# A change to a kernel

A Trainium2 kernel in raw Bass. Each change is traced through the code before it is run; then its result is given, and at the end why.

## The inputs

From the reference program:

~~~python
kernel_name = 'mk_gnn_ffn_d2_gnn_r16_b7a4e7'
~~~

The reference program's inputs, by name, type and shape:

~~~text
x: float32 [6250, 256]
src: int32 [100000]
dst: int32 [100000]
edge_attr_64: float32 [100000, 64]
L0_gnn_W_fc: float32 [256, 256]
L0_gnn_W_e: float32 [64, 256]
L0_gnn_attn_h: float32 [8, 32]
L0_gnn_attn_e: float32 [8, 32]
L0_gnn_attn_t: float32 [8, 32]
L0_gnn_bias: float32 [8, 32]
L0_ffn_sW1: float32 [256, 256]
L0_ffn_sb1: float32 [256]
L0_ffn_sW2: float32 [256, 128]
L0_ffn_sb2: float32 [128]
L0_ffn_sW3: float32 [128, 256]
L0_ffn_sb3: float32 [256]
L0_ffn_eW1: float32 [4, 256, 128]
L0_ffn_eb1: float32 [4, 128]
L0_ffn_eW2: float32 [4, 128, 64]
L0_ffn_eb2: float32 [4, 64]
L0_ffn_eW3: float32 [4, 64, 256]
L0_ffn_eb3: float32 [4, 256]
L0_ffn_gW: float32 [256, 4]
L0_ffn_gb: float32 [4]
L1_gnn_W_src: float32 [256, 256]
L1_gnn_gamma: float32 [256]
L1_gnn_beta: float32 [256]
L1_ffn_router_w: float32 [32, 256]
L1_ffn_router_b: float32 [32]
L1_ffn_W1: float32 [32, 256, 64]
L1_ffn_b1: float32 [32, 64]
L1_ffn_W2: float32 [32, 64, 256]
L1_ffn_b2: float32 [32, 256]
~~~

## The kernel

This version passes the check below. Parts that the changes do not touch are left out, as marked.

~~~python
from contextlib import ExitStack, contextmanager
import concourse.bass as bass
from concourse import mybir
fp32 = mybir.dt.float32
bf16 = mybir.dt.bfloat16
i32 = mybir.dt.int32
u32 = mybir.dt.uint32
ALU = mybir.AluOpType
ACT = mybir.ActivationFunctionType
AX = mybir.AxisListType
P = 125
N, E, D = 6250, 100000, 256
NT = N // P
EP = 128
ES = 784
EA = EP * ES
EF = E // ES
EL = E - EF * ES
KD = D // 128
# ... lines 20 to 24 left out
NR = N + 2 + EP
QB = 112
UT = 16
# ... lines 28 to 31 left out
LOW = -1.0e30
# ... lines 33 to 35 left out
ds = bass.ds
PARTS = (slice(0, 112), slice(112, P))
def hold(eng, sem, value, pace):
    eng.wait_ge(sem, value)
    eng.sem_inc(pace, 1)
# ... lines 41 to 54 left out
def program(nc, x, src, dst, edge_attr, W_fc, W_e, attn_h, attn_e, attn_t, bias, sW1, sb1, sW2, sb2, sW3, sb3,
            eW1, eb1, eW2, eb2, eW3, eb3, gW, gb, W_src, gamma, beta, router_w, router_b, W1, b1, W2, b2, out):
    ctx = ExitStack()
    def dram(name, shape, dt=fp32):
        return nc.dram_tensor(name, shape, dt, kind="Internal").ap()
    FT = dram("ft_rows", (N, D + H0))
    ETD = dram("et_rows", (N, H0))
    STARTD = dram("et_at_starts", (EA, H0))
    PRED = dram("score_parts", (EA, H0))
    CONTD = dram("edge_goes_on", (EA,))
    RANKD = dram("edge_rank", (EA,))
# ... lines 66 to 68 left out
    with ctx:
        def sb(stack, name, shape, dt=fp32):
            return stack.enter_context(nc.sbuf_tensor(name, shape, dt))
        def ps(stack, name, shape, dt=fp32):
            return stack.enter_context(nc.psum_tensor(name, shape, dt))
# ... lines 74 to 77 left out
        def gather_sem(name):
            return ctx.enter_context(nc.semaphore(name))
        @contextmanager
        def phase():
            with ExitStack() as stack:
                current.append((stack, []))
                yield
                with nc.Block() as block:
                    @block.sync
                    def _(sp):
                        for one in current[-1][1]:
                            sp.sem_clear(one)
# ... lines 90 to 92 left out
        sem.gather = lambda name, n=1: [gather_sem(f"{name}{k}") for k in range(n)]
        pace = {e: ctx.enter_context(nc.semaphore(f"pace_{e}")) for e in ("pe", "act", "dve", "pool", "sp")}
        MEAN = sb(ctx, "MEAN", [P, NT])
        RSTD = sb(ctx, "RSTD", [P, NT])
        ST = sb(ctx, "ST", [P, NT * 6])
        ident = sb(ctx, "ident", [128, 128])
        iota = sb(ctx, "iota", [128, 128])
        below = sb(ctx, "below", [128, 128])
        ones = sb(ctx, "ones", [1, 128])
        epsc = sb(ctx, "epsc", [128, 1])
        DEG = sb(ctx, "DEG", [P, NT])
        RDEG = sb(ctx, "RDEG", [P, NT])
        FIRSTI = sb(ctx, "FIRSTI", [P, NT], i32)
        RANKI = sb(ctx, "RANKI", [P, NT], i32)
# ... lines 107 to 112 stand in the diff
            X = sb(s, "X0", [P, NT * D])
            constants(nc, sem, ident, iota, below, ones, epsc)
# ... lines 115 to 124 stand in the diff
            add_attention(nc, sb, sem, sems, pace, x, RSUMD, RANKI, bias, X, ST)
            norm_stats(nc, sb, sem, "b", X, ST, MEAN, RSTD, epsc)
            gated_experts(nc, sb, ps, sem, sems, pace, sW1, sb1, sW2, sb2, sW3, sb3, eW1, eb1, eW2, eb2, eW3, eb3,
                          gW, gb, X, ST, MEAN, RSTD, ident, ones)
        with phase(), ExitStack() as s:
# ... lines 130 to 133 left out
            ACC = sb(s, "ACC1", [128, KD * NR])
            sum_segments(nc, sb, ps, sem, sems, pace, "b", XND, iota, SRCT, RELT, BASEI, ACC)
            rank_rows(nc, sb, ps, sem, sems, pace, "b", ident, W_src, ACC, RSUMD)
        M1 = sb(ctx, "M1", [128, KD, NE * EH])
        M2 = sb(ctx, "M2", [EH + 1, NE, D])
        with phase():
            mean_layer(nc, sb, ps, sem, sems, pace, RSUMD, RANKI, RDEG, gamma, beta, W1, W2, b2, M1, M2, X, ST, MEAN, RSTD,
                       ident, epsc)
        PAY = sb(ctx, "PAY", [P, NT, PW])
        POSI = sb(ctx, "POSI", [P, NT], i32)
        TE1 = sb(ctx, "TE1", [1, TL], i32)
        TE2 = sb(ctx, "TE2", [1, TL], i32)
        with phase():
            norm_stats(nc, sb, sem, "d", X, ST, MEAN, RSTD, epsc)
            route_tokens(nc, sb, ps, sem, sems, router_w, router_b, X, MEAN, RSTD, ident, iota, below, ones, PAY, POSI, TE1, TE2)
            expert_tiles(nc, sb, ps, sem, sems, SORTD, PAY, POSI, TE1, TE2, M1, b1, M2, ident, out)
def constants(nc, sem, ident, iota, below, ones, epsc):
    set0 = sem("const_set")
    with nc.Block() as block:
        @block.gpsimd
        def _(pool):
            nc.gpsimd.memset(ident[:, :], 0.0).then_inc(set0, 1)
# ... lines 156 to 165 left out
def norm_stats(nc, sb, sem, tag, X, ST, MEAN, RSTD, epsc, rows=False):
    stats_done, sd_done = sem(f"stats_done_{tag}"), sem(f"sd_done_{tag}")
    with ExitStack() as s:
        MV = sb(s, f"MV{tag}", [P, NT, 2])
        SD = sb(s, f"SD{tag}", [P, NT])
        with nc.Block() as block:
# ... lines 172 to 185 left out
            def _(act):
                act.wait_ge(stats_done, 1)
                nc.scalar.activation(SD[:, :], MV[:, :, 1], ACT.Sqrt, bias=epsc[0:P, :]).then_inc(sd_done, 1)
def row_stats(nc, ST, X, i):
    nc.vector.bn_stats(ST[:, ds(i * 6, 6)], X[:, ds(i * D, D)])
def embed_nodes(nc, sb, ps, sem, sems, pace, x, W_fc, attn_h, attn_t, X, ST, MEAN, RSTD, ident, epsc, FT, ETD):
    x_in, w_in = sem("x_in"), sem("w_in")
    with ExitStack() as s:
# ... lines 194 to 230 left out
        with nc.Block() as block:
# ... lines 232 to 241 left out
            def _(pe):
                pe.sem_inc(xn_free, 2)
# ... lines 244 to 249 left out
                def rest(g, k, more):
# ... lines 251 to 253 left out
                    pe.sem_inc(xn_free, 1)
# ... lines 255 to 263 left out
            def _(act):
                act.sem_inc(row_ready, 2)
                def copy(g, k):
                    hold(act, t_ready, g + 1, pace["act"])
                    nc.scalar.activation(xnT[k][:, :], pT[k][:, 0:GT * KD * P], ACT.Copy).then_inc(xT_ready, 1)
                def rest(g, k, more):
# ... lines 270 to 273 left out
                    nc.scalar.activation(row[k][:, 0, :], pF[k][0][0:P, 0:WX], ACT.Copy)
                    nc.scalar.activation(row[k][:, 1, :], pF[k][1][0:P, 0:WX], ACT.Copy).then_inc(row_ready, 1)
                alternate(act, NGR, copy, rest)
            @block.sync
            def _(sp):
                for k in range(2):
                    sp.sem_inc(stored[k], 32)
# ... lines 281 to 283 left out
                        sp.dma_start(to[:, ds(g * GT, GT), :], row[k][:, :, a:b]).then_inc(stored[k], 16)
                alternate(sp, NGR, lambda g, k: None, store)
# ... lines 286 to 292 stand in the diff
        V = sb(s, "V", [EP, ES * H0])
        F = sb(s, "F", [EP, ES * H0])
# ... lines 295 to 297 left out
        with ExitStack() as t:
            QI = sb(t, "QI", [QB, ES // QB, EP], i32)
            QF = sb(t, "QF", [QB, ES // QB, EP])
# ... lines 301 to 316 left out
            with nc.Block() as block:
                @block.sync
                def _(sp):
# ... lines 320 to 329 left out
                    sp.dma_start(DXI[1:EP, 0:1], dv[:, ES - 1:ES], allow_slow_non_contiguous=True).then_inc(ld, 16)
                    sp.dma_start(DXI[0:EF - 1, ES + 1:ES + 2], dv[1:EF, 0:1], allow_slow_non_contiguous=True).then_inc(ld, 16)
                    sp.dma_start(DXI[EF - 1:EF, ES + 1:ES + 2], dl[:, 0:1]).then_inc(ld, 16)
                    sp.dma_start(QI[:, 0:NB, :], src[0:NB * QB * EP].rearrange("(b q p) -> q b p", q=QB, p=EP)).then_inc(ld, 16)
# ... lines 334 to 338 left out
                    sp.dma_start(STARTD.rearrange("(p j) h -> p (j h)", j=ES), F[:, :]).then_inc(zero_in, 16)
                    sp.wait_ge(zero_in, 16)
                @block.vector
                def _(dve):
# ... lines 343 to 368 left out
                    for b in range(ES // QB):
                        dve.wait_ge(qt, b + 1)
                        nc.vector.tensor_copy(SRCT[:, b * QB:(b + 1) * QB], pQ[0:EP, 0:QB]).then_inc(qc, 1)
                @block.tensor
                def _(pe):
                    pe.wait_ge(prep, 2)
                    for b in range(ES // QB):
                        if b:
                            pe.wait_ge(qc, b)
                        nc.tensor.transpose(pQ[0:EP, 0:QB], QF[:, b, :], ident[0:QB, 0:QB]).then_inc(qt, 1)
# ... lines 379 to 381 left out
            hot, hot_free = sems("hot", 2), sems("hot_free", 2)
            ev = edge_attr[0:EF * ES, :].rearrange("(p j) d -> p (j d)", j=ES)
            el = edge_attr[EF * ES:E, :].rearrange("(o j) d -> o (j d)", o=1)
            with nc.Block() as block:
                @block.sync
                def _(sp):
                    for c in range(NCH):
# ... lines 389 to 394 left out
                        else:
                            sp.sem_inc(e_in[k], 16)
                @block.tensor
                def _(pe):
                    for k in range(2):
                        pe.sem_inc(e_free[k], 1)
                        pe.sem_inc(hot_free[k], 1)
                        pe.sem_inc(sc_free[k], 1)
                    nc.tensor.matmul(pH[0:P, 0:NT], ZB[:, 0:P], ZB[:, 0:NT], start=True, stop=False,
                                     skip_group_check=True)
                    def chunk(g, k):
# ... lines 406 to 417 left out
                        pe.sem_inc(e_free[k], 1)
# ... lines 419 to 430 left out
                def _(act):
                    def chunk(g, k):
                        hold(act, tr[k], g + 1, pace["act"])
                        nc.scalar.activation(eT[k][:, 0:4 * EP], pE[k][:, 0:4 * EP], ACT.Copy)
                        nc.scalar.activation(eT[k][:, 4 * EP:8 * EP], pX[k][:, 0:4 * EP], ACT.Copy).then_inc(cp[k], 1)
                        hold(act, sc[k], g + 1, pace["act"])
                        nc.scalar.activation(V[:, ds((g * 2 + k) * (C * H0), C * H0)], pS[k][:, 0:C * H0],
                                             ACT.Copy).then_inc(sc_free[k], 1)
# ... lines 439 to 443 left out
                def _(dve):
                    def chunk(g, k):
# ... lines 446 to 451 left out
                        last.then_inc(hot[k], 1)
# ... lines 453 to 461 left out
            with nc.Block() as block:
                @block.vector
                def _(dve):
# ... lines 465 to 481 left out
                    for n, to in enumerate((FIRSTI, RANKI)):
# ... lines 483 to 489 left out
        with ExitStack() as t:
# ... lines 491 to 494 left out
            C0 = sb(t, "C0", [EP, H0])
            OFF = sb(t, "OFF", [EP, 1])
# ... lines 497 to 502 stand in the diff
            in_, c0_in, v_done, out_ = sem("starts_in"), sem.gather("c0_in")[0], sem("parts_done"), sem("parts_out")
            c_done, rtot, rpre, rk_done = sem("cont_done"), sem("rank_totals"), sem("rank_prefix"), sem("ranks_done")
            rk_out, rq_in, rq_done, rt, rtc = (sem("ranks_out"), sem("ranks_in"), sem("ranks_rel"), sem("ranks_T"),
# ... lines 506 to 508 left out
            with nc.Block() as block:
                @block.gpsimd
                def _(pool):
                    pool.dma_start(ETS[:, :], ETD.rearrange("(p i) h -> p (i h)", i=NT)).then_inc(et_in, 16)
                    pool.wait_ge(et_in, 16)
                    for i in range(NT):
                        pool.indirect_dma_start(STARTD[:, :], bass.IndirectOffsetOnAxis(ap=FIRSTI[:, i:i + 1], axis=0),
                                                ETS[:, i * H0:(i + 1) * H0], None,
                                                bounds_check=EA - 1, oob_is_err=False).then_inc(st, 16)
                    pool.indirect_dma_start(C0[:, :], None, ETD[:, :],
                                            bass.IndirectOffsetOnAxis(ap=DXI[:, 1:2], axis=0)).then_inc(c0_in, 16)
                @block.sync
                def _(sp):
                    sp.wait_ge(c_done, 1)
                    sp.dma_start(CONTD.rearrange("(p j) -> p j", j=ES), CONT[:, :]).then_inc(out_, 16)
                    sp.wait_ge(rk_done, 1)
                    sp.dma_start(RANKD.rearrange("(p j) -> p j", j=ES), RK[:, :]).then_inc(rk_out, 16)
                    sp.wait_ge(rk_out, 16)
# ... lines 527 to 532 stand in the diff
                    sp.dma_start(PRED.rearrange("(p j) h -> p (j h)", j=ES), V[:, :]).then_inc(out_, 16)
                    sp.wait_ge(out_, 32)
                @block.tensor
                def _(pe):
                    pe.wait_ge(rtot, 1)
                    nc.tensor.matmul(pR[0][:, 0:1], below[:, :], TOTR[:, :], start=True, stop=True).then_inc(rpre, 1)
                    for b in range(ES // QB):
# ... lines 540 to 550 stand in the diff
                    nc.vector.tensor_tensor_scan(RK[:, :], ONE[:, :], RK[:, :], 0.0, ALU.mult, ALU.add)
                    dve.drain()
                    nc.vector.tensor_copy(TOTR[:, :], RK[:, ES - 1:ES]).then_inc(rtot, 1)
                    dve.wait_ge(rpre, 1)
# ... lines 555 to 561 stand in the diff
                    for b in range(ES // QB):
                        last = nc.vector.tensor_scalar(RQ[:, b, :], RQ[:, b, :], OFFQ[:, b:b + 1], None, ALU.subtract)
# ... lines 564 to 584 stand in the diff
        SC = sb(s, "SCT", [EP, H0, UT])
        CT = sb(s, "CTU", [128, EP + 1])
        PEN = sb(s, "PENU", [128, EP + 1])
# ... lines 588 to 594 left out
        Q = sb(s, "Qends", [128, 7, UT])
        QS = sb(s, "QS", [H0, 7 * UT])
        MR = sb(s, "MR", [H0, UT + 1])
# ... lines 598 to 605 stand in the diff
        BU1 = sb(s, "BU1", [128, 1])
        WP = sb(s, "WP", [H0, UT + 1])
        AL = [sb(s, f"AL{k}", [128, 2, KD, UT]) for k in range(SL)]
# ... lines 609 to 612 left out
        NBK = 4
        pA = [ps(s, f"apA{m}", [128, 512]) for m in range(NBK)]
        MQ, SQ, FQ, GQ, CQ, PQ, WQ = range(7)
        ld, sel, sel2 = sem("parts_in"), sem("sel_set"), sem("sel_T")
        with nc.Block() as block:
            @block.sync
            def _(sp):
                cv = CONTD.rearrange("(c m j) -> m c j", m=UT, j=EP)
# ... lines 621 to 624 left out
            def _(pool):
                for one in (HSEL, HSELT):
                    nc.gpsimd.memset(one[:, :], 1.0).then_inc(sel, 1)
# ... lines 628 to 630 left out
                for one, pat, base, mul in ((HSEL, [[-UT, H0]], 0, 1), (HSEL, [[UT, H0]], UT - 1, -1),
                                            (HSELT, [[1, 128]], 0, -UT), (HSELT, [[-1, 128]], UT - 1, UT)):
                    nc.gpsimd.affine_select(out=one[:, :], in_=one[:, :], compare_op=ALU.is_ge, fill=0.0,
# ... lines 634 to 641 left out
                nc.gpsimd.iota(BU[:, :], pattern=[[-1, UT]], base=0, channel_multiplier=1,
                               allow_small_or_imprecise_dtypes=True).then_inc(sel2, 1)
            @block.vector
            def _(dve):
                nc.vector.memset(CONTU[:, NCH * EP:NCH * EP + 1], 0.0)
                nc.vector.memset(ACC[:, :], 0.0)
# ... lines 648 to 654 stand in the diff
                nc.vector.memset(TR[:, :], 1.0)
                dve.wait_ge(sel2, 1)
                dve.drain()
                for h in range(H0):
                    nc.vector.scalar_tensor_tensor(MSEL[:, :], BU[:, :], float(h * UT), MSEL[:, :], ALU.is_equal, ALU.add)
                    dve.drain()
                nc.vector.tensor_copy(pL[0:EP, 256:256 + EP], iota[0:EP, 0:EP])
# ... lines 662 to 666 left out
        g_in, pre_in = sem.gather("arows", SL), sems("pre_in", SL)
# ... lines 668 to 673 left out
        hot, hot_free, w_ready = sem("ahot"), sem("ahot_free"), sem("aweighted")
        fc_ready, val_ready = sems("firsts_ready", 2), sems("firsts_done", 2)
        prod, pfree = sems("aprod", NBK), sems("abank_free", NBK)
# ... lines 677 to 681 left out
        with nc.Block() as block:
            @block.gpsimd
            def _(pool):
                for t in range(ES):
# ... lines 686 to 688 left out
                    pool.indirect_dma_start(G[c % SL][:, m, :], None, FT[:, :],
                                            bass.IndirectOffsetOnAxis(ap=SRCT[:, t:t + 1], axis=0)
                                            ).then_inc(g_in[c % SL], 16)
            @block.sync
            def _(sp):
                pv = PRED.rearrange("(t p) h -> p t h", p=EP)
                def load(c, k, i, more=True):
                    hold(sp, pre_free, c + 1, pace["sp"])
                    sp.dma_start(PRE[k][:, :, :], pv[:, ds(c * UT, UT), :]).then_inc(pre_in[k], 16)
                sp.sem_inc(pre_free, SL)
                rotate(sp, NCH, SL, lambda c, k, i: None, load)
            @block.scalar
            def _(act):
                regs = [[act.alloc_register(f"abase{h}_{m}") for m in range(HT)] for h in range(2)]
                acc = ACC[:, :].rearrange("p (c r) -> p c r", c=KD)
                def penalties(c):
                    nc.scalar.activation(CT[:, :], CONTU[:, ds(c * EP, EP + 1)], ACT.Copy)
                    nc.scalar.activation(PEN[:, :], CONTU[:, ds(c * EP, EP + 1)], ACT.Identity, bias=LOWC[:, :],
                                         scale=-LOW).then_inc(pen_ready, 1)
# ... lines 708 to 713 left out
                def first(c, k, i):
                    act.sem_inc(fc_ready[1], 1)
# ... lines 716 to 718 left out
                def finish(h, n):
                    hold(act, val_ready[h], n, pace["act"])
                    for j in range(HT):
                        r = act.snap(regs[h][j], min_val=0, max_val=N + 1)
                        nc.scalar.activation(acc[:, :, ds(r, 1)], VAL[h][:, :, j:j + 1], ACT.Copy)
                def rest(c, k, i, more):
                    steps = {3: exponentials, 9: chain}
                    for h in range(2):
                        act.load(regs[h], BASEI[0:1, ds(c * UT + h * HT, HT)])
                        for j in range(HT):
                            m = h * HT + j
                            if more and m in steps:
                                steps[m](c + 1)
# ... lines 732 to 742 stand in the diff
                            finish(1, c + 1)
                    if not (isinstance(c, int) and c + 2 >= NCH):
                        penalties(c + 2)
                    finish(0, c + 1)
                act.load(regs[1], BASEI[0:1, 0:HT])
                rotate(act, NCH, SL, first, rest)
                finish(1, NCH + 1)
            @block.tensor
            def _(pe):
                pe.sem_inc(g_free, SL * WG)
                pe.sem_inc(hot_free, SL)
                for b in range(NBK):
                    pe.sem_inc(pfree[b], 1)
                def scores(c):
                    hold(pe, e_ready, c + 1, pace["pe"])
                    nc.tensor.transpose(pU[:, 0:EP], SC[:, :, :].rearrange("p h m -> p (h m)"),
                                        ident[0:EP, 0:EP]).then_inc(u_ready, 1)
# ... lines 760 to 763 left out
                def own_shares(c):
                    hold(pe, s_ready, c + 1, pace["pe"])
                    nc.tensor.matmul(pQ[:, 128:128 + UT], HSELT[:, :], R["be"][:, :], start=True, stop=True).then_inc(bu_ready, 1)
# ... lines 767 to 772 left out
                def attention(c):
                    hold(pe, a_ready, c + 1, pace["pe"])
                    nc.tensor.transpose(pV[0:EP, 0:128], U["a"][:, :], ident[:, :]).then_inc(at_ready, 1)
# ... lines 776 to 778 left out
                def rest(c, k, i, more):
                    steps = {0: scores, 8: ends}
                    hold(pe, hot, c * 2 + 2, pace["pe"])
                    for m in range(UT):
                        if more and m in steps:
                            steps[m](c + 1)
                        b = m % NBK
                        if m % WB == 0:
# ... lines 787 to 793 stand in the diff
                            hold(pe, prod[b], c * CPB + m // NBK + 1, pace["pe"])
                            pe.sem_inc(g_free, 1)
                    pe.sem_inc(hot_free, 1)
# ... lines 797 to 800 left out
                rotate(pe, NCH, SL, first, rest)
            @block.vector
            def _(dve):
                def scores(c, k, i):
                    hold(dve, g_in[k], i * (16 * UT) + 16 * UT, pace["dve"])
                    hold(dve, pre_in[k], i * 16 + 16, pace["dve"])
                    nc.vector.tensor_tensor(SC[:, :, :].rearrange("p h m -> p m h"), G[k][:, :, D:RW], PRE[k][:, :, :], ALU.add)
                    dve.drain()
                    dve.sem_inc(pre_free, 1)
                    nc.vector.scalar_tensor_tensor(SC[:, :, :], SC[:, :, :], SLOPE, SC[:, :, :], ALU.mult,
                                                   ALU.max).then_inc(e_ready, 1)
# ... lines 812 to 818 stand in the diff
                def maxima(c):
                    hold(dve, u_ready, c + 1, pace["dve"])
# ... lines 821 to 829 left out
                def sums(c):
# ... lines 831 to 864 left out
                def joint_shares(c):
# ... lines 866 to 868 left out
                    nc.vector.tensor_tensor(R["sb"][:, :], ends_of(GQ), XA[:, 1, :], ALU.mult)
# ... lines 870 to 884 left out
                    nc.vector.tensor_tensor(R["an"][:, :], R["tn"][:, :], R["sn"][:, :], ALU.mult).then_inc(s_ready, 1)
# ... lines 886 to 894 left out
                def weight(c, k, n):
# ... lines 896 to 898 left out
                    v = G[k][:, m:m + WB, 0:D].rearrange("p m (h d) -> p m h d", d=HD)
                    nc.vector.tensor_tensor(v, v, pV[0:EP, 0:128].rearrange("p (h m) -> p h m", m=UT)[:, :, m:m + WB].rearrange("p h m -> p m h").unsqueeze(3)
                                            .to_broadcast([EP, WB, H0, HD]), ALU.mult).then_inc(w_ready, 1)
                def shares_before(c, k):
                    hold(dve, su_ready, c + 1, pace["dve"])
                    nc.vector.tensor_copy(AL[k][:, :, :, :],
                                          pL[:, 0:2 * KD * UT].rearrange("p (n f m) -> p n f m", f=KD, m=UT))
# ... lines 906 to 914 stand in the diff
                                                            VAL[1 - h][:, f, HT - 1:HT], ALU.mult, ALU.add)
                    last.then_inc(val_ready[h], 1)
                def first(c, k, i):
# ... lines 918 to 920 left out
                    sums(c)
# ... lines 922 to 925 left out
                def rest(c, k, i, more):
# ... lines 927 to 936 left out
                    firsts(c + 1, (k - 1) % SL, 1)
                    if more:
                        sums(n)
# ... lines 940 to 947 left out
                        attention(n)
                rotate(dve, NCH, SL, first, rest)
# ... lines 950 to 1018 stand in the diff
        col = [sb(s, f"col{tag}{k}", [128, KD * P]) for k in range(K)]
        row = [sb(s, f"rrow{tag}{k}", [P, D]) for k in range(K)]
# ... lines 1021 to 1025 left out
        with nc.Block() as block:
            @block.scalar
            def _(act):
                v = ACC[:, :].rearrange("p (c r) -> p c r", c=KD)
                for k in range(K):
                    act.sem_inc(t_ready[k], 1)
                with act.Fori(0, NT // K) as g:
                    for k in range(K):
                        hold(act, t_ready[k], g + 1, pace["act"])
                        nc.scalar.activation(col[k][:, :].rearrange("p (c r) -> p c r", c=KD),
                                             v[:, :, ds((g * K + k) * P, P)], ACT.Copy).then_inc(c_ready[k], 1)
# ... lines 1037 to 1053 left out
            def _(dve):
                for k in range(K):
                    dve.sem_inc(r_ready[k], 1)
# ... lines 1057 to 1062 left out
            def _(sp):
                if weight is not None:
                    sp.dma_start(W[:, :, :], weight.rearrange("(k p) n -> p k n", p=128)).then_inc(w_in, 16)
                for k in range(K):
                    sp.sem_inc(r_out[k], 16)
# ... lines 1068 to 1073 left out
def add_attention(nc, sb, sem, sems, pace, x, RSUMD, RANKI, bias, X, ST):
    K = 5
    b_in = sem("bias_in")
    with ExitStack() as s:
# ... lines 1078 to 1080 left out
        y_in, y_free, idx_ready = sem.gather("y_in", 2), sems("y_free", 2), sems("yidx_ready", 2)
        with nc.Block() as block:
            @block.sync
            def _(sp):
# ... lines 1085 to 1087 left out
                sp.dma_start(BI[:, :], bias.rearrange("h d -> (h d)").partition_broadcast(P)).then_inc(b_in, 16)
                sp.wait_ge(b_in, 48)
            @block.gpsimd
            def _(pool):
                with pool.Fori(0, NT // (2 * K)) as g:
                    for k in range(2):
                        hold(pool, y_free[k], g + 1, pace["pool"])
                        nc.gpsimd.memset(Y[k][:, :], 0.0).then_inc(idx_ready[k], 1)
                        nc.gpsimd.tensor_copy(idx[k][:, :], RANKI[:, ds((g * 2 + k) * K, K)]).then_inc(idx_ready[k], 1)
                        hold(pool, idx_ready[k], g * 2 + 2, pace["pool"])
                        for m in range(K):
                            pool.indirect_dma_start(Y[k][:, m * D:(m + 1) * D], None, RSUMD[:, :],
                                                    bass.IndirectOffsetOnAxis(ap=idx[k][:, m:m + 1], axis=0),
                                                    bounds_check=N - 1, oob_is_err=False).then_inc(y_in[k], 16)
            @block.vector
            def _(dve):
                for k in range(2):
                    dve.sem_inc(y_free[k], 1)
                dve.wait_ge(b_in, 48)
                with dve.Fori(0, NT // (2 * K)) as g:
                    for k in range(2):
# ... lines 1109 to 1116 left out
                        dve.sem_inc(y_free[k], 1)
                        for m in range(K):
                            row_stats(nc, ST, X, (g * 2 + k) * K + m)
def store_normed(nc, sb, sem, sems, pace, X, MEAN, RSTD, XND):
    K = 5
    with ExitStack() as s:
# ... lines 1123 to 1125 left out
        with nc.Block() as block:
# ... lines 1127 to 1136 left out
            def _(sp):
                for k in range(2):
                    sp.sem_inc(n_out[k], 32)
# ... lines 1140 to 1146 left out
def gated_experts(nc, sb, ps, sem, sems, pace, sW1, sb1, sW2, sb2, sW3, sb3, eW1, eb1, eW2, eb2, eW3, eb3, gW, gb,
                  X, ST, MEAN, RSTD, ident, ones):
    NB = NG * EH2 // 128
    with ExitStack() as s:
# ... lines 1151 to 1187 left out
        NM = KD + 1 + NG + NB
        bank = [n % 3 for n in range(NM)]
        per = [bank.count(b) for b in range(3)]
        with nc.Block() as block:
            @block.sync
            def _(sp):
# ... lines 1194 to 1213 left out
                for to, of in loads:
                    sp.dma_start(to, of, allow_slow_non_contiguous=True).then_inc(w_in, 16)
# ... lines 1216 to 1227 left out
        with nc.Block() as block:
# ... lines 1229 to 1307 left out
            def _(act):
                def normed(g, k):
                    hold(act, t_ready, g + 1, pace["act"])
                    nc.scalar.activation(xT[k][:, :, :].rearrange("p c (k q) -> p k c q", q=P),
                                         pT[:, 0:GT * KD * P].rearrange("p (k c q) -> p k c q", c=KD, q=P),
                                         ACT.Copy).then_inc(x_ready, 1)
# ... lines 1314 to 1322 left out
                def rest(g, k, more):
                    def mid(n, to, b):
                        hold(act, m_ready[bank[n]], g * per[bank[n]] + n // 3 + 1, pace["act"])
                        nc.scalar.activation(to, pM[bank[n]][:, 0:GC], ACT.Relu, bias=b).then_inc(m_read[bank[n]], 1)
# ... lines 1327 to 1338 left out
                    act.sem_inc(e2_ready, 1)
# ... lines 1340 to 1343 left out
            def _(pe):
                for b in range(3):
                    pe.sem_inc(m_read[b], 1)
                for m in range(GT):
                    pe.sem_inc(o_read[m], 1)
                pe.sem_inc(l_read, 1)
                pe.sem_inc(wt_copied, 1)
# ... lines 1351 to 1413 left out
def mean_layer(nc, sb, ps, sem, sems, pace, RSUMD, RANKI, RDEG, gamma, beta, W1, W2, b2, M1, M2, X, ST, MEAN,
               RSTD, ident, epsc):
    K = 5
    with ExitStack() as s:
# ... lines 1418 to 1422 left out
        SC = sb(s, "SC", [128, KD])
        SH = sb(s, "SH", [128, KD])
# ... lines 1425 to 1522 left out
        with nc.Block() as block:
            @block.scalar
            def _(act):
                for m in range(K):
                    act.sem_inc(zt_ready[m], 1)
                with act.Fori(0, NT // K) as g:
                    for m in range(K):
                        hold(act, zt_ready[m], g + 1, pace["act"])
                        for c in range(KD):
                            last = nc.scalar.activation(zr[m][:, c, :], Z[:, c, ds((g * K + m) * P, P)], ACT.Relu,
                                                        bias=SH[:, c:c + 1], scale=SC[:, c:c + 1])
# ... lines 1534 to 1568 left out
def route_tokens(nc, sb, ps, sem, sems, router_w, router_b, X, MEAN, RSTD, ident, iota, below, ones, PAY, POSI, TE1, TE2):
    NGR = NT // GT
    with ExitStack() as s:
# ... lines 1572 to 1595 left out
        w_in, rt, rw_ready, id_set = sem("rw_in"), sem("router_T"), sem("router_Tcopied"), sem("ids_set")
# ... lines 1597 to 1743 left out
def expert_tiles(nc, sb, ps, sem, sems, SORTD, PAY, POSI, TE1, TE2, M1, b1, M2, ident, out):
    S = 4
    TS = 16
    RG = 16
    with ExitStack() as s:
# ... lines 1749 to 1758 left out
        pR = [ps(s, f"spR{k}", [128, 512]) for k in range(2)]
# ... lines 1760 to 1767 left out
        with nc.Block() as block:
# ... lines 1769 to 1853 left out
            def _(dve):
                for k in range(2):
                    nc.vector.memset(hT[k][EH:EH + 1, :], 1.0).then_inc(one_set, 1)
                regs = [dve.alloc_register(f"tb1_{m}") for m in range(RG)]
# ... lines 1858 to 1908 left out
~~~

## The check

Each version is built for the chip and then run in the instruction-level simulator with its race detector on. The run must end, and the outputs must be finite and agree with the reference within bounds. A version can fail by a data race, a semaphore race, a deadlock, NaN or inf, wrong values, a read of memory that it has not written, or a refusal by the build. The simulator fills memory that was never written with NaN and refuses most reads of bytes that still belong to an earlier tile. The race detector takes semaphore waits and drains, with what follows from them, as order. Queue order serves between TensorE's matmuls and transposes, except in the row-tile case below; on another engine it does not order a compute instruction's write after an earlier compute instruction's read, whatever the distance. It also counts as data races, when nothing orders them, two engines on one PSUM bank and 32-partition quadrant, reads included; two matmuls from different row tiles of one tiling mode into one bank and quadrant; and two Pool instructions in which different Q7 cores both read or both write the same 16 partitions, the cores being counted from each operand's start partition. A wait on an engine's compute instruction covers its earlier compute instructions. Most reads of SBUF or PSUM bytes last written under another tensor's name are refused, padding included.

## Change 1, to the kernel above

~~~diff
--- before.py
+++ after.py
@@ -107,6 +107,7 @@
         SRCT = sb(ctx, "SRCT", [EP, ES], i32)
         RELT = sb(ctx, "RELT", [EP, ES])
         BASEI = sb(ctx, "BASEI", [1, ES], i32)
+        GOES = sb(ctx, "GOES", [EP, ES])
         def xt(i):
             return X[:, ds(i * D, D)]
         with phase(), ExitStack() as s:
@@ -115,10 +116,10 @@
             embed_nodes(nc, sb, ps, sem, sems, pace, x, W_fc, attn_h, attn_t, X, ST, MEAN, RSTD, ident, epsc, FT, ETD)
         with phase():
             prepare_edges(nc, sb, ps, sem, sems, pace, src, dst, edge_attr, W_e, attn_e, ident, iota, below,
-                          ETD, STARTD, PRED, CONTD, RANKD, DEG, RDEG, FIRSTI, RANKI, SRCT, RELT, BASEI)
+                          ETD, STARTD, PRED, CONTD, RANKD, DEG, RDEG, FIRSTI, RANKI, SRCT, RELT, GOES, BASEI)
         with phase(), ExitStack() as s:
             ACC = sb(s, "ACC0", [128, KD * NR])
-            attend(nc, sb, ps, sem, sems, pace, FT, PRED, CONTD, ident, iota, SRCT, RELT, BASEI, ACC)
+            attend(nc, sb, ps, sem, sems, pace, FT, PRED, CONTD, ident, iota, SRCT, RELT, GOES, BASEI, ACC)
             rank_rows(nc, sb, ps, sem, sems, pace, "a", ident, None, ACC, RSUMD)
         X = sb(ctx, "X", [P, NT * D])
         with phase():
@@ -286,7 +287,7 @@
                 for k in range(2):
                     sp.wait_ge(stored[k], 32 * ((NGR + 1 - k) // 2 + 1))
 def prepare_edges(nc, sb, ps, sem, sems, pace, src, dst, edge_attr, W_e, attn_e, ident, iota, below,
-                  ETD, STARTD, PRED, CONTD, RANKD, DEG, RDEG, FIRSTI, RANKI, SRCT, RELT, BASEI):
+                  ETD, STARTD, PRED, CONTD, RANKD, DEG, RDEG, FIRSTI, RANKI, SRCT, RELT, GOES, BASEI):
     C = 16
     NCH = ES // C
     with ExitStack() as s:
@@ -497,6 +498,8 @@
             TOTR = sb(t, "TOTR", [EP, 1])
             RQ = sb(t, "RQ", [QB, ES // QB, EP])
             OFFQ = sb(t, "OFFQ", [QB, ES // QB])
+            NEXQ = sb(t, "NEXQ", [QB, ES // QB])
+            GQ = sb(t, "GQ", [QB, ES // QB, EP])
             BASEF = sb(t, "BASEF", [1, ES])
             pR = [ps(t, f"pR{k}", [128, 512]) for k in range(2)]
             et_in, st = sem.gather("et_loaded")[0], sem.gather("starts")[0]
@@ -527,6 +530,10 @@
                     sp.dma_start(RQ[:, :, :], RANKD.rearrange("(b q p) -> q b p", q=QB, p=EP)).then_inc(rq_in, 16)
                     sp.dma_start(BASEF[:, :], RANKD.rearrange("(o t p) -> o t p", o=1, p=EP)[:, :, 0],
                                  allow_slow_non_contiguous=True).then_inc(rq_in, 16)
+                    rv = RANKD.rearrange("(b q p) -> q b p", q=QB, p=EP)
+                    sp.dma_start(NEXQ[0:QB - 1, :], rv[1:QB, :, 0], allow_slow_non_contiguous=True).then_inc(rq_in, 16)
+                    sp.dma_start(NEXQ[QB - 1:QB, 0:ES // QB - 1], rv[0:1, 1:ES // QB, 0],
+                                 allow_slow_non_contiguous=True).then_inc(rq_in, 16)
                     sp.wait_ge(st, 16 * NT)
                     sp.dma_start(F[:, :], STARTD.rearrange("(p j) h -> p (j h)", j=ES)).then_inc(in_, 16)
                     sp.wait_ge(v_done, 1)
@@ -540,11 +547,13 @@
                         pe.wait_ge(rq_done, 1)
                         if b >= 2:
                             pe.wait_ge(rtc, b - 1)
-                        nc.tensor.transpose(pR[b % 2][:, 0:QB], RQ[:, b, :], ident[0:QB, 0:QB]).then_inc(rt, 1)
+                        nc.tensor.transpose(pR[b % 2][:, 0:QB], RQ[:, b, :], ident[0:QB, 0:QB])
+                        nc.tensor.transpose(pR[b % 2][:, 128:128 + QB], GQ[:, b, :], ident[0:QB, 0:QB]).then_inc(rt, 1)
                 @block.vector
                 def _(dve):
                     nc.vector.tensor_tensor(CONT[:, :], DX[:, 1:ES + 1], DX[:, 0:ES], ALU.is_equal).then_inc(c_done, 1)
                     nc.vector.memset(ONE[:, :], 1.0)
+                    nc.vector.memset(NEXQ[:, :], -1.0)
                     dve.drain()
                     nc.vector.tensor_scalar(RK[:, :], CONT[:, :], -1.0, 1.0, ALU.mult, ALU.add)
                     dve.drain()
@@ -555,7 +564,9 @@
                     nc.vector.tensor_scalar(OFF[:, :], pR[0][:, 0:1], 1.0, None, ALU.subtract)
                     dve.drain()
                     nc.vector.tensor_scalar(RK[:, :], RK[:, :], OFF[:, :], None, ALU.add).then_inc(rk_done, 1)
-                    dve.wait_ge(rq_in, 32)
+                    dve.wait_ge(rq_in, 64)
+                    for b in range(ES // QB):
+                        nc.vector.tensor_scalar(GQ[:, b, :], RQ[:, b, :], NEXQ[:, b:b + 1], None, ALU.is_equal)
                     nc.vector.tensor_copy(BASEI[:, :], BASEF[:, :])
                     nc.vector.tensor_copy(OFFQ[:, :], RQ[:, :, 0])
                     dve.drain()
@@ -564,21 +575,23 @@
                     last.then_inc(rq_done, 1)
                     for b in range(ES // QB):
                         dve.wait_ge(rt, b + 1)
-                        nc.vector.tensor_copy(RELT[:, b * QB:(b + 1) * QB], pR[b % 2][:, 0:QB]).then_inc(rtc, 1)
+                        nc.vector.tensor_copy(RELT[:, b * QB:(b + 1) * QB], pR[b % 2][:, 0:QB])
+                        nc.vector.tensor_copy(GOES[:, b * QB:(b + 1) * QB], pR[b % 2][:, 128:128 + QB]).then_inc(rtc, 1)
                     dve.wait_ge(in_, 16)
                     dve.wait_ge(c0_in, 16)
                     for h in range(H0):
                         nc.vector.tensor_tensor_scan(head(F, h), CONT[:, :], head(F, h), C0[:, h:h + 1], ALU.mult, ALU.add)
                     dve.drain()
                     nc.vector.tensor_tensor(V[:, :], V[:, :], F[:, :], ALU.add).then_inc(v_done, 1)
-def attend(nc, sb, ps, sem, sems, pace, FT, PRED, CONTD, ident, iota, SRCT, RELT, BASEI, ACC):
+def attend(nc, sb, ps, sem, sems, pace, FT, PRED, CONTD, ident, iota, SRCT, RELT, GOES, BASEI, ACC):
     NCH = ES // UT
     SL = 3
     HT = UT // 2
     RW = D + H0
     with ExitStack() as s:
         G = [sb(s, f"G{k}", [EP, UT, RW]) for k in range(SL)]
-        HOT = [sb(s, f"AHOT{k}", [EP, UT, EP]) for k in range(SL)]
+        HW = EP + 1
+        HOT = [sb(s, f"AHOT{k}", [EP, UT, HW]) for k in range(SL)]
         PRE = [sb(s, f"PRE{k}", [EP, UT, H0]) for k in range(SL)]
         CONTU = sb(s, "CONTU", [128, NCH * EP + 1])
         LOWC = sb(s, "LOWC", [128, 1])
@@ -598,8 +611,11 @@
         TR = sb(s, "TR", [H0, UT + 1])
         XA = sb(s, "XA", [H0, 3, UT])
         R = {n: sb(s, f"R_{n}", [H0, UT]) for n in ("pc", "mn", "d0", "d1", "ta", "tw", "tn", "sb", "sn", "be", "aw", "an")}
-        FC = [sb(s, f"FC{h}", [128, KD, HT]) for h in range(2)]
-        LC = [sb(s, f"LC{h}", [128, KD, HT]) for h in range(2)]
+        FL = sb(s, "FL", [128, KD, 2 * HT + SL * UT])
+        def first_at(h):
+            return h * HT
+        def carry_at(k, h):
+            return 2 * HT + k * UT + h * HT
         VAL = [sb(s, f"VAL{h}", [128, KD, HT]) for h in range(2)]
         FT1 = [sb(s, f"FT1{h}", [128, KD, HT]) for h in range(2)]
         BU = sb(s, "BU", [128, UT])
@@ -648,7 +664,7 @@
                 nc.vector.memset(MSEL[:, :], 0.0)
                 nc.vector.memset(LOWC[:, :], LOW)
                 nc.vector.memset(WP[:, :], 0.0)
-                for one in (FC[1], LC[1], VAL[0]):
+                for one in (FL, VAL[0]):
                     nc.vector.memset(one[:, :, :], 0.0)
                 nc.vector.memset(AL[SL - 1][:, :, :, :], 0.0)
                 nc.vector.memset(MR[:, :], LOW)
@@ -732,11 +748,12 @@
                             b = m % NBK
                             hold(act, prod[b], c * CPB + m // NBK + 1, pace["act"])
                             r = act.snap(regs[h][j], min_val=0, max_val=N + 1)
-                            sums = pA[b][:, 0:2 * EP].rearrange("p (c r) -> p c r", c=KD)
+                            sums = pA[b][:, 0:KD * HW].rearrange("p (c r) -> p c r", c=KD)
+                            f = first_at(h) + j
+                            n = carry_at(k, h) + j + 1 if m < UT - 1 else carry_at((k + 1) % SL, 0)
                             act.drain()
-                            nc.scalar.activation(LC[h][:, :, j:j + 1], acc[:, :, ds(r, 1)], ACT.Copy)
-                            nc.scalar.activation(FC[h][:, :, j:j + 1], sums[:, :, 0:1], ACT.Copy)
-                            nc.scalar.activation(acc[:, :, ds(r + 1, EP - 1)], sums[:, :, 1:EP], ACT.Copy).then_inc(pfree[b], 1)
+                            nc.scalar.activation(acc[:, :, ds(r + 1, EP - 1)], sums[:, :, 1:EP], ACT.Copy)
+                            nc.scalar.activation(FL[:, :, f:n + 1:n - f], sums[:, :, 0:HW:EP], ACT.Copy).then_inc(pfree[b], 1)
                         hold(act, pfree[NBK - 1], c * CPB + (h + 1) * (CPB // 2) + 1, pace["act"])
                         act.sem_inc(fc_ready[h], 1)
                         if h == 0:
@@ -787,7 +804,7 @@
                             hold(pe, w_ready, c * WG + m // WB + 1, pace["pe"])
                         hold(pe, pfree[b], c * CPB + m // NBK + 1, pace["pe"])
                         for f in range(KD):
-                            last = nc.tensor.matmul(pA[b][:, f * EP:(f + 1) * EP], G[k][:, m, f * 128:(f + 1) * 128],
+                            last = nc.tensor.matmul(pA[b][:, f * HW:(f + 1) * HW], G[k][:, m, f * 128:(f + 1) * 128],
                                                     HOT[k][:, m, :], start=True, stop=True)
                         last.then_inc(prod[b], 1)
                         if m % WB == WB - 1:
@@ -812,7 +829,8 @@
                 def onehots(c, k, h):
                     if h == 0:
                         dve.wait_ge(hot_free, c + 1)
-                    nc.vector.tensor_tensor(HOT[k][:, h * HT:(h + 1) * HT, :],
+                        nc.vector.tensor_copy(HOT[k][:, :, EP], GOES[:, ds(c * UT, UT)])
+                    nc.vector.tensor_tensor(HOT[k][:, h * HT:(h + 1) * HT, 0:EP],
                                             pL[0:EP, 256:256 + EP].unsqueeze(1).to_broadcast([EP, HT, EP]),
                                             RELT[:, ds(c * UT + h * HT, HT)].unsqueeze(2).to_broadcast([EP, HT, EP]),
                                             ALU.is_equal).then_inc(hot, 1)
@@ -906,9 +924,9 @@
                 def firsts(n, k, h):
                     a = slice(h * HT, (h + 1) * HT)
                     dve.wait_ge(fc_ready[h], n)
-                    nc.vector.tensor_tensor(FT1[h][:, :, :], LC[h][:, :, :], AL[k][:, 1, :, a], ALU.mult)
-                    dve.drain()
-                    nc.vector.tensor_tensor(FT1[h][:, :, :], FT1[h][:, :, :], FC[h][:, :, :], ALU.add)
+                    nc.vector.tensor_tensor(FT1[h][:, :, :], FL[:, :, carry_at(k, h):carry_at(k, h) + HT], AL[k][:, 1, :, a], ALU.mult)
+                    dve.drain()
+                    nc.vector.tensor_tensor(FT1[h][:, :, :], FT1[h][:, :, :], FL[:, :, first_at(h):first_at(h) + HT], ALU.add)
                     dve.drain()
                     for f in range(KD):
                         last = nc.vector.tensor_tensor_scan(VAL[h][:, f, :], AL[k][:, 0, f, a], FT1[h][:, f, :],
@@ -950,69 +968,79 @@
                 firsts(NCH + 1, (NCH - 1) % SL, 1)
 def sum_segments(nc, sb, ps, sem, sems, pace, tag, TABLE, iota, SRCT, RELT, BASEI, ACC):
     K = 8
+    R = 4
+    NG8 = ES // K
     with ExitStack() as s:
-        G = [[sb(s, f"G{tag}{k}_{m}", [EP, D]) for m in range(K)] for k in range(2)]
+        G = [[sb(s, f"G{tag}{k}_{m}", [EP, D]) for m in range(K)] for k in range(R)]
         HOT = [sb(s, f"HOT{tag}{k}", [EP, K, EP]) for k in range(2)]
         OFF = [sb(s, f"OFF{tag}{k}", [EP, K, EP]) for k in range(2)]
         NREL = [sb(s, f"NREL{tag}{k}", [EP, K]) for k in range(2)]
         pA = [ps(s, f"pA{tag}{m}", [128, 512]) for m in range(K)]
-        g_in = [sem.gather(f"rows_in_{tag}{k}", K) for k in range(2)]
+        g_in = [sem.gather(f"rows_in_{tag}{k}", K) for k in range(R)]
         hot, prod = sems(f"onehot_{tag}", 2), sems(f"prod_{tag}", K)
         pfree = sems(f"sum_bank_free_{tag}", K)
+        def groups(eng, body):
+            with eng.Fori(0, NG8 // R) as g:
+                for k in range(R):
+                    body(g, g * R + k, k)
+            for k in range(NG8 % R):
+                body(NG8 // R, NG8 // R * R + k, k)
         with nc.Block() as block:
             @block.gpsimd
             def _(pool):
                 for t in range(ES):
                     g, m = divmod(t, K)
-                    if m == 0 and g >= 2:
-                        pool.wait_ge(prod[K - 1], g + 1)
-                    pool.indirect_dma_start(G[g % 2][m][:, :], None, TABLE[:, :],
+                    if m == 0 and g >= R:
+                        pool.wait_ge(prod[K - 1], g - R + 3)
+                    pool.indirect_dma_start(G[g % R][m][:, :], None, TABLE[:, :],
                                             bass.IndirectOffsetOnAxis(ap=SRCT[:, t:t + 1], axis=0)
-                                            ).then_inc(g_in[g % 2][m], 16)
+                                            ).then_inc(g_in[g % R][m], 16)
             @block.tensor
             def _(pe):
                 pe.sem_inc(prod[K - 1], 2)
-                with pe.Fori(0, ES // (2 * K)) as g:
-                    for k in range(2):
-                        hold(pe, hot[k], g + 1, pace["pe"])
-                        for m in range(K):
-                            hold(pe, g_in[k][m], g * 16 + 16, pace["pe"])
-                            pe.wait_ge(pfree[m], g * 2 + k + 1)
-                            for c in range(KD):
-                                last = nc.tensor.matmul(pA[m][:, c * EP:(c + 1) * EP], G[k][m][:, c * 128:(c + 1) * 128],
-                                                        HOT[k][:, m, :], start=True, stop=True)
-                            last.then_inc(prod[m], 1)
+                def group(r, g, k):
+                    hold(pe, hot[k % 2], r * 2 + k // 2 + 1, pace["pe"])
+                    for m in range(K):
+                        hold(pe, g_in[k][m], r * 16 + 16, pace["pe"])
+                        pe.wait_ge(pfree[m], g + 1)
+                        for c in range(KD):
+                            o = (k % 2) * KD * EP + c * EP
+                            last = nc.tensor.matmul(pA[m][:, o:o + EP], G[k][m][:, c * 128:(c + 1) * 128],
+                                                    HOT[k % 2][:, m, :], start=True, stop=True)
+                        last.then_inc(prod[m], 1)
+                groups(pe, group)
             @block.scalar
             def _(act):
-                with act.Fori(0, ES // (2 * K)) as g:
-                    for k in range(2):
-                        nc.scalar.activation(NREL[k][:, :], RELT[:, ds((g * 2 + k) * K, K)], ACT.Copy, scale=-1.0)
-                        act.drain()
-                        for m in range(K):
-                            nc.scalar.activation(OFF[k][:, m, :], iota[0:EP, 0:EP], ACT.Abs, bias=NREL[k][:, m:m + 1])
-                        act.drain()
-                        act.wait_ge(prod[K - 1], g * 2 + k + 1)
-                        nc.scalar.activation(HOT[k][:, :, :], OFF[k][:, :, :], ACT.Relu, bias=1.0,
-                                             scale=-1.0).then_inc(hot[k], 1)
+                def group(r, g, k):
+                    k2 = k % 2
+                    nc.scalar.activation(NREL[k2][:, :], RELT[:, ds(g * K, K)], ACT.Copy, scale=-1.0)
+                    act.drain()
+                    for m in range(K):
+                        nc.scalar.activation(OFF[k2][:, m, :], iota[0:EP, 0:EP], ACT.Abs, bias=NREL[k2][:, m:m + 1])
+                    act.drain()
+                    act.wait_ge(prod[K - 1], g + 1)
+                    nc.scalar.activation(HOT[k2][:, :, :], OFF[k2][:, :, :], ACT.Relu, bias=1.0,
+                                         scale=-1.0).then_inc(hot[k2], 1)
+                groups(act, group)
             @block.vector
             def _(dve):
                 for m in range(K):
-                    dve.sem_inc(pfree[m], 1)
+                    dve.sem_inc(pfree[m], 2)
                 nc.vector.memset(ACC[:, :], 0.0)
                 dve.drain()
                 regs = [dve.alloc_register(f"base_{tag}{m}") for m in range(K)]
                 acc = ACC[:, :].rearrange("p (c r) -> p c r", c=KD)
-                with dve.Fori(0, ES // (2 * K)) as g:
-                    for k in range(2):
-                        t = (g * 2 + k) * K
-                        dve.load(regs, BASEI[0:1, ds(t, K)])
-                        for m in range(K):
-                            r = dve.snap(regs[m], min_val=0, max_val=N + 1)
-                            dve.wait_ge(prod[m], g * 2 + k + (3 if m == K - 1 else 1))
-                            nc.vector.tensor_tensor(acc[:, :, ds(r, EP)], acc[:, :, ds(r, EP)],
-                                                    pA[m][:, 0:2 * EP].rearrange("p (c r) -> p c r", c=KD),
-                                                    ALU.add).then_inc(pfree[m], 1)
-                            dve.drain()
+                def group(r, g, k):
+                    dve.load(regs, BASEI[0:1, ds(g * K, K)])
+                    for m in range(K):
+                        b = dve.snap(regs[m], min_val=0, max_val=N + 1)
+                        dve.wait_ge(prod[m], g + (3 if m == K - 1 else 1))
+                        o = (k % 2) * KD * EP
+                        nc.vector.tensor_tensor(acc[:, :, ds(b, EP)], acc[:, :, ds(b, EP)],
+                                                pA[m][:, o:o + KD * EP].rearrange("p (c r) -> p c r", c=KD),
+                                                ALU.add).then_inc(pfree[m], 1)
+                        dve.drain()
+                groups(dve, group)
 def rank_rows(nc, sb, ps, sem, sems, pace, tag, ident, weight, ACC, RSUMD):
     K = 5
     with ExitStack() as s:
~~~

### Trace

1. The hunks, in order.
- `program`: adds `GOES` [128, 784] fp32 and passes it to `prepare_edges` and `attend`.
- `prepare_edges` allocations: `NEXQ` [112, 7] and `GQ` [112, 7, 128].
- Sync block: two more DMAs from `RANKD` into `NEXQ`, on `rq_in`.
- PE: a second transpose into `pR[b % 2][:, 128:240]`, which now carries `rt`.
- DVE: memset of `NEXQ`; the `rq_in` wait goes from 32 to 64; seven `is_equal` into `GQ`; a copy into `GOES` now carries `rtc`.
- `attend`: `HOT` widens to `HW` = 129; `FC` and `LC` become `FL` [128, 2, 64], zeroed by memset.
- `attend` ACT: the drain stays, three copies become two, one of them a strided write into `FL`.
- `attend` PE: outputs at `f * 129`. DVE: `HOT[k][:, :, 128]` from `GOES`; `firsts` reads `FL`.
- `sum_segments`: `G` goes from 2 to 4 sets; `pfree[m]` starts at 2 instead of 1; `pA[m]` is used in two column halves; loops run through `groups`.

2. `NEXQ` writers. Is the memset ordered before the DMAs that overwrite it? The memset precedes `dve.drain()`, later the DVE increments `rk_done`, and SP runs `sp.wait_ge(rk_done, 1)` before both DMAs. The DMAs cover rows 0..110 in all columns and row 111 in columns 0..5; element [111, 6] keeps -1. All bytes are written, and four DMAs of 16 give `rq_in` 64.

3. `GQ` against the in-place update of `RQ`. The `is_equal` ops read `RQ`, then `dve.drain()` comes before the subtract that rewrites `RQ`. PE's `wait_ge(rq_done, 1)` covers the earlier `GQ` writes. For b = 2 PE waits `rtc >= 1`, which now sits on the `GOES` copy, the later of the two reads of `pR[0]` for b = 0. DVE reads after `rt >= b + 1`, incremented by the second transpose. Bank `pR[b % 2]` is therefore never shared at once.

4. Space. `GOES` adds 3136 bytes per partition, `GQ` 3584, `HOT` 192. In `sum_segments`, `G` grows from 16 KiB to 32 KiB. Printed tensors alive there: `ACC1` is 2 × 6380 × 4 = 51040 bytes, `X` 51200, `G` 32768, `HOT` and `OFF` 16384, `SRCT`, `RELT`, `BASEI`, `GOES` 12544, small constants about 5 KiB: near 165 KiB of about 208. Other allocations are left out, so no full total can be formed. The gather semaphores rise from 16 to 32; the total cannot be formed either.

5. `attend` indices. `f:n + 1:n - f` names two columns, f and n. For k = 0, h = 0, j = 0: f = 0, n = 17. For k = 2, h = 1, j = 6: f = 14, n = 16 + 32 + 8 + 7 = 63, the last column. For m = 15, k = 2: n = `carry_at(0, 0)` = 16, f = 15, step 1. `sums[:, :, 0:HW:EP]` picks columns 0 and 128. `KD * HW` = 258 fp32 fits a 512-column bank. `HOT[k][:, :, EP]` is written after `dve.wait_ge(hot_free, c + 1)` and before the op that increments `hot`, which covers it.

6. `FL` reuse. The first-columns take over the role of `FC[h]`, written at the same point of the loop. Carry slot (k + 1) column 0 is written at the end of chunk c and read by `firsts` for the next chunk after `fc_ready[0]`; its previous reader was three chunks back, ordered by `val_ready` through `finish`. For h = 0, j = 7 the target is `carry_at(k, 1)`, last read three chunks earlier too. The call order of `firsts` is partly left out; the printed lines give no conflict.

7. `sum_segments`, the `G` ring. `NG8` = 98 = 24 × 4 + 2, so the tail runs groups 96 and 97 with r = 24. `prod[7]` starts at 2 and reads g + 3 after group g. Pool for g = 4 waits `prod[7] >= 3`, meaning group 0 is done, whose slot it refills; for g = 97 it waits 96, group 93, slot 1. PE waits `g_in[k][m] >= r * 16 + 16`: 16 at r = 0, 400 in the tail, the 25th fill of slots 0 and 1. These counts agree.

8. The `hot` counts. `hot[k % 2]` waits `r * 2 + k // 2 + 1`: groups 0, 2, 4 wait 1, 2, 3 on `hot[0]`; group 96 waits 49, the 49th even group. ACT waits `prod[7] >= g + 1`, group g - 2 finished, the last reader of `HOT[k2]`. The drain after the `NREL` write separates the `OFF` rewrite from the earlier read. Closed.

9. The PSUM banks `pA[m]`. Each is [128, 512] fp32, one 2 KiB bank. Even groups write columns 0..255, odd groups 256..511, on all 128 partitions. `dve.sem_inc(pfree[m], 2)` starts the count at 2, and PE runs `pe.wait_ge(pfree[m], g + 1)`. Group 0 needs 1, group 1 needs 2: both are met by the initial value. Group 1's matmul into `pA[0][:, 256:384]` therefore waits on no DVE instruction. DVE reads `pA[0][:, 0:256]` for group 0 after `prod[0] >= 1`.

10. Does any other wait order those two accesses? PE's waits for group 1 are `hot[1] >= 1`, from ACT, which waited `prod[7] >= 2`, met at the start; and `g_in[1][0] >= 16`, from Pool, which waits nothing for g < 4. Neither passes through DVE. In the other direction DVE's read depends only on group 0's matmuls. The same holds on: for group 50 PE needs 51, DVE's add for group 48, while the add for group 49 reads the same bank. The Trainium skill, "PSUM — Partial Sum Buffer", states that two engines on one bank and quadrant collide even at disjoint columns, and the check counts this as a data race. The unordered pair exists on every schedule.

11. Is `pfree[m] >= 1` a semaphore race, since the value jumps from 0 to 2? One increment meets both the waits for 1 and for 2. Later values come one at a time from the DVE's ordered adds, with a drain after each, so wait g + 1 is always met by the add of group g - 2. No ambiguity arises. `prod[7]`, also started at 2, behaves alike.

12. Weighing. The build finds legal operands and, on the printed lines, enough space. `prepare_edges` and `attend` run first and their new accesses close in steps 2 to 6; any error in carry values would show only at the final comparison. `sum_segments` is reached before that, and the TensorE write of group 1 into bank `pA[0]` is unordered with the VectorE read of group 0 from it. The version is expected to fail there with a data race on a PSUM bank.

Verdict before the run: it fails with a data race (chance of passing: 5 in 100).

### Result

The version failed with a data race.

~~~text
PsumBankConflict: PSUM bank conflict (core 0): DVE READ(pAb0) and the earlier PE WRITE(pAb0) both use PSUM bank 0, partitions 0-31, and nothing orders them: the earlier instruction is PE instruction #4822 and engine DVE is only synchronized with PE instructions through #4806.
Prior Instruction I-12899 :  PE Matmult out=[dt.float32@pAb0_set+384:[[512, 128], [1, 128]]] in=[dt.float32@HOTb1_set:[[1024, 128], [1, 128]], dt.float32@Gb1_0_set+128:[[256, 128], [1, 128]]] start_tensor_calc=True stop_tensor_calc=True tile_size=(128, 128) tile_position=(0, 0)  update:S[prod_b0]++1
Current Instruction I-13263 : DVE TensorTensor out=[dt.float32@ACC1_set:R[DVE_tmp_13266][[12760, 128], [6380, 2], [1, 128]]] in=[dt.float32@ACC1_set:R[DVE_tmp_13266][[12760, 128], [6380, 2], [1, 128]], dt.float32@pAb0_set:[[512, 128], [1, 256]]] op=AluOpType.add  update:S[sum_bank_free_b0]++1
~~~

## Trying a fix

Steps 9 and 10 found this. PE #4822 writes `pAb0` column 384 for group 1, the VectorE add reads columns 0 to 255, and DVE is ordered only through #4806. The credit in `dve.sem_inc(pfree[m], 2)` must be one: eight banks are in use, leaving none spare.

~~~diff
--- before.py
+++ after.py
@@ -1026,5 +1026,5 @@
             def _(dve):
                 for m in range(K):
-                    dve.sem_inc(pfree[m], 2)
+                    dve.sem_inc(pfree[m], 1)
                 nc.vector.memset(ACC[:, :], 0.0)
                 dve.drain()
~~~

With one credit, group g's matmul into bank m waits for the add of group g - 1, and that add waits for its own matmuls, so accesses alternate. No cycle of waits arises, space is unchanged, and the four sets of `G` and the column halves stay. The remaining risk is a wrong carry value from `GOES` or `FL`, seen only in the final comparison; the printed indices agree, so passing is likely. Chance of passing: 88 in 100.

The patched version passed the check.

The run confirms that a credit of one orders the two engines on each bank; it was not run on a chip. It cures the fault but gives up the two-group lead, so the column halves of `pA[m]` no longer allow a write of one half beside a read of the other. The matmul named in the message writes columns 384 to 511, not column 384 alone. "must be one" holds only while the products of all groups with the same `m` share a bank. The eight banks do not force that layout: a product fills 256 of 512 columns, so even groups could use four banks and odd groups the other four. One order that serves then: the two products in a bank are written before either is read, and both read before the bank is written again.

## Why change 1 failed

Two engines may not use one PSUM bank and quadrant at once, even at disjoint columns. The rule comes from the message and the Trainium skill, "PSUM — Partial Sum Buffer". On a chip an overlap raises `PSUM_COLLISION` and can corrupt reads (not run). Before the change, `pfree[m]` started at 1, so PE waited for the previous group's add before it wrote the bank again.

The trace in hindsight. Steps 9 and 10 decided it, with the right bank, engines and cause; their counts recompute. One phrase in step 9 is false: "waits on no DVE instruction". The matmul waits on `dve.sem_inc(pfree[m], 2)`, though on no DVE read of the bank. Step 4 could not form the space or semaphore totals; the version built and ran, which settles both. Step 6 rested on left-out calls of `firsts`; the patched version keeps the `prepare_edges` and `attend` changes, so the checker accepts them, which settles nothing about the chip.

To carry over. When a change double-buffers a matmul output inside one PSUM tensor and raises the initial value of its free semaphore, check whether the two halves lie in one 2 KiB bank and touch the same 32-partition quadrant. If they do, every TensorE write of one half must be ordered, before or after, against the other engine's access to the other half.
